# A change to a kernel

A Trainium2 kernel in raw Bass for eight cores. Each change is traced through the code before it is run; then its result is given, and at the end why.

## The inputs

From the reference program:

~~~python
kernel_name = 'mk_adj_resnorm_d1_adj_r2_5cf552'
_drawn_inputs = setup_inputs
def setup_inputs(seed: int=0):
    np.random.seed(seed)
    _w = jnp.asarray
    def _rec_inputs():
        import jax
        import jax.numpy as jnp
        _gk = jax.random.key(seed)
        x = 7.22e-05 + 1 * jax.random.normal(jax.random.fold_in(_gk, 1), (8, 1024, 512), jnp.float32)
        _a = jax.random.bernoulli(jax.random.fold_in(_gk, 2), 0.00390625, (1024, 1024))
        _a = jnp.logical_or(_a, jnp.eye(1024, dtype=bool))
        _af = _a.astype(jnp.float32)
        adj = _af
        return (x, adj)
    x, adj = _rec_inputs()
    def _L0_gnn_setup():
        import jax, jax.numpy as jnp
        import numpy as np
        EPS = 1e-08
        def _row_stochastic_causal(A, causal_mask):
            A = A * causal_mask
            deg = jnp.maximum(A.sum(axis=-1, keepdims=True), EPS)
            return A / deg
        key = jax.random.key(seed)
        k = jax.random.split(key, 5)
        B, N, D = (4, 1024, 512)
        s = 1.0 / np.sqrt(D)
        h = jax.random.normal(k[0], (B, N, D), dtype=jnp.float32)
        W_lang = jax.random.normal(k[1], (D, D), dtype=jnp.float32) * s
        W_grav = jax.random.normal(k[2], (D, D), dtype=jnp.float32) * s
        W_V = jax.random.normal(k[3], (D, D), dtype=jnp.float32) * s
        W_O = jax.random.normal(k[4], (D, D), dtype=jnp.float32) * s
        causal_mask = jnp.tril(jnp.ones((N, N), dtype=jnp.float32))
        gate_logit = jnp.zeros((), jnp.float32)
        log_sigma = jnp.zeros((), jnp.float32)
        return {'h': h, 'causal_mask': causal_mask, 'W_lang': W_lang, 'W_grav': W_grav, 'W_V': W_V, 'W_O': W_O, 'gate_logit': gate_logit, 'log_sigma': log_sigma}
    _L0_gnn_all = _L0_gnn_setup()
    _L0_gnn_in = {k: v for k, v in _L0_gnn_all.items() if k in ('W_lang', 'W_grav', 'W_V', 'W_O', 'gate_logit', 'log_sigma')}
    del _L0_gnn_all
    return {'x': x, 'adj': adj, 'L0_gnn_W_lang': _L0_gnn_in['W_lang'], 'L0_gnn_W_grav': _L0_gnn_in['W_grav'], 'L0_gnn_W_V': _L0_gnn_in['W_V'], 'L0_gnn_W_O': _L0_gnn_in['W_O'], 'L0_gnn_gate_logit': _L0_gnn_in['gate_logit'], 'L0_gnn_log_sigma': _L0_gnn_in['log_sigma']}
def setup_inputs(seed=0):
    import zlib
    import numpy as np
    out = dict(_drawn_inputs(seed))
    spreads = {}
    factors = {}
    for name, (base, spread) in spreads.items():
        noise = np.random.default_rng([zlib.crc32(name.encode()), seed]).standard_normal(out[name].shape)
        drawn = base * np.exp(spread * noise) if base else spread * noise
        out[name] = jnp.asarray(drawn.astype(out[name].dtype))
    for name, factor in factors.items():
        out[name] = (out[name] * factor).astype(out[name].dtype)
    return out
~~~

## The kernel

This version passes the check below. Parts that the changes do not touch are left out, as marked.

~~~python
from contextlib import ExitStack
import concourse.bass as bass
from concourse import mybir
P = 128
F32 = mybir.dt.float32
F16 = mybir.dt.float16
U32 = mybir.dt.uint32
ALU = mybir.AluOpType
ACT = mybir.ActivationFunctionType
AX_X = mybir.AxisListType.X
CORES = 8
EPS = 1e-8
# ... lines 13 to 16 left out
BANK = 512
BANKS = 8
DMA = 16
WARM_UP = 12
HI, LO = 0, 1
L, G = 0, 1
WL, WG, WV, WO, WVO = range(5)
def program(nc, x, xT, adj, WlT, Wg_blocks, Wv, WoT, gate_logit, log_sigma, y):
    N, D = x.shape
    NT = N // P
    DC = D // P
    HALVES = N // BANK
    UPPER = NT * (NT - 1) // 2
    DIAG = 2 * UPPER
    row_base = [sum(NT - 1 - r for r in range(i)) for i in range(NT)]
    HALF = NT // 2
    halves = [slice(h * BANK, (h + 1) * BANK) for h in range(HALVES)]
# ... lines 34 to 37 left out
    pieces_of = [[p for p, piece in enumerate(w_pieces) if piece[0] == n] for n in range(5)]
    setup_jobs = [("raw", (L, c, 0)) for c in range(DC)] + [("z", (L, c, 1)) for c in range(DC)]
    setup_jobs += [("z", (G, c, h)) for h in (1, 0) for c in range(DC)] + [("wvo", i) for i in range(DC)]
    SETUP = len(setup_jobs)
# ... lines 42 to 44 left out
    def zs_to(n):
        return min(n + 1, ZS)
    SETUP_BANKS = 7
    TOP_BANK = 7
    top_after = {11: "vo"}
    w_top_after = {8: (WV,), 9: (WO,)}
    scale_after = {11: ("vo", WV, WO + 1)}
    hi_after = {3: pieces_of[WG], 11: pieces_of[WV], 12: pieces_of[WO]}
    tops = {name: n + 1 for n, name in enumerate(("l", "x", "g", "vo", "wvo"))}
# ... lines 54 to 68 stand in the diff
    normalise_in_row = [()] * 5 + [(0,), (1,), (2,)]
    out_banks = [4, 5] * (NT // 2)
    def rest(in_row):
        return range(in_row[LAST][-1] + 1, NT)
    with ExitStack() as ctx:
        def sb(name, shape, dt=F32):
            return ctx.enter_context(nc.sbuf_tensor(name, shape, dt))
        def signal(name):
            return ctx.enter_context(nc.semaphore(name))
        banks = ctx.enter_context(nc.psum_tensor("banks", [P, BANKS, BANK], F32))
# ... lines 79 to 88 stand in the diff
        wvo = sb("wvo", [P, 2, DC, D], F16)
        ident = sb("ident", [P, P])
        xT32 = sb("xT32", [P, HALVES, DC, BANK])
        xs = sb("xs", [P, 2, DC, N], F16)
        z = [sb("zl", [P, 2, DC, N], F16), sb("zg", [P, 2, DC, N], F16)]
        vo = sb("vo", [P, 2, NT, D], F16)
        low_l = sb("low_l", [P, HALF * NT + HALF * HALF, P])
        low_g_late = sb("low_g_late", [P, HALF * HALF, P])
        acc = [sb("acc_l", [P, LAST, P]), sb("acc_g", [P, LAST, P])]
        rn_b = sb("rn_b", [P, N])
        nsq_b = sb("nsq_b", [P, N])
# ... lines 100 to 106 stand in the diff
        wscale = sb("wscale", [P, 5])
        wtmp = sb("wtmp", [P, 6])
        xpart = sb("xpart", [P, len(x_pieces)])
        xmax = sb("xmax", [P, 1])
        xtop = sb("xtop", [P, 1])
        sx = sb("sx", [P, 1])
        xtmp = sb("xtmp", [P, 1])
        fraw = sb("fraw", [P, 1])
        gate = sb("gate", [P, 1])
# ... lines 116 to 128 left out
        ones = sb("ones", [P, 1])
        coef = sb("coef", [P, NT, 2])
        stats = sb("stats", [P, NT, 2, 6])
        mv = sb("mv", [P, NT, 2])
        lnp = sb("lnp", [P, NT, 3])
        x_loaded = [signal(f"x_piece{n}_loaded") for n in range(len(x_pieces))]
        wl_loaded = [signal(f"wl{c}_loaded") for c in range(DC)]
        w_loaded = {n: [signal(f"w{n}_half{h}_loaded") for h in range(2)] for n in (WG, WV, WO)}
# ... lines 137 to 148 stand in the diff
        x_hi = [signal(f"x_half{h}_hi") for h in range(HALVES)]
        w_hi = signal("w_hi")
        scalars_exp = signal("scalars_exp")
        proj_hi = signal("proj_hi")
# ... lines 153 to 159 stand in the diff
        scale_ready = signal("scale_ready")
        w_lo = signal("w_lo")
        proj_drained = signal("proj_drained")
        gram_drained = [signal("gram_l_drained"), signal("gram_g_drained")]
        spread_read = signal("spread_read")
        sq_ready = signal("sq_ready")
        nsq_ready = signal("nsq_ready")
        rn_ready = signal("rn_ready")
        low_g_ready = signal("low_g_ready")
        row_g_ready = signal("row_g_ready")
        coef_ready = signal("coef_ready")
# ... lines 171 to 177 stand in the diff
        vec_link = signal("vec_link")
        ident_zero = signal("ident_zero")
        ident_ready = signal("ident_ready")
        halves_ready = signal("halves_ready")
        wl_scaled = signal("wl_scaled")
        wl_lo = signal("wl_lo")
        x_scaled = signal("x_scaled")
        x_lo = [signal(f"x_half{h}_lo") for h in range(HALVES)]
# ... lines 186 to 196 left out
        rows = flat(xs, "p h c n -> p (h c n)").bitcast(F32).rearrange("p (t d) -> p t d", t=NT)
# ... lines 198 to 204 left out
        def low_columns(k, i):
            runs = [(slice(0, min(i + 1, HALF)), low_blocks[k][0][:, i:min(i, HALF - 1) * NT + i + 1:NT, :])]
            if i >= HALF:
                runs.append((slice(HALF, i + 1),
                             low_blocks[k][1][:, i - HALF:(i - HALF) * HALF + i - HALF + 1:HALF, :]))
            return runs
        def low_diagonal(k):
            return [(slice(0, HALF), low_blocks[k][0][:, 0:(HALF - 1) * (NT + 1) + 1:NT + 1, :]),
                    (slice(HALF, NT), low_blocks[k][1][:, 0:HALF * HALF:HALF + 1, :])]
        def mask_up(i):
            return mask[:, row_base[i]:row_base[i] + LAST - i, :]
        def mask_low(i):
            return mask[:, UPPER + row_base[i]:UPPER + row_base[i] + LAST - i, :]
        def tiles(row):
            return row.rearrange("p (t q) -> p t q", q=P)
        def gram_cols(i):
            if i < HALF:
                return slice((i + 1) * P, N)
            start = (i + 1) % 2 * BANK
            return slice(start, start + (LAST - i) * P)
        low_l_flat = flat(low_l, "p s q -> p (s q)")
        w32 = [low_l_flat[:, n * DC * D:(n + 1) * DC * D].rearrange("p (c e) -> p c e", c=DC) for n in (WL, WG, WV)]
        w32 += [flat(vo, "p h t d -> p (h t d)").bitcast(F32)[:, 0:DC * D].rearrange("p (c e) -> p c e", c=DC),
                flat(low_g_late, "p s q -> p (s q)").rearrange("p (c e) -> p c e", c=DC)]
        def in_parts(t):
            return t.rearrange("p (h c e) -> p h c e", h=2, c=DC)
        wv_s = in_parts(low_l_flat.bitcast(F16)[:, 0:2 * DC * D])
        wo_s = in_parts(flat(vo, "p h t d -> p (h t d)")[:, 2 * DC * D:4 * DC * D])
        w_split = [wl, wg, wv_s, wo_s, wvo]
        kt = [flat(w, "p h c e -> p (h c e)").rearrange("p (s h t q) -> p s h t q", s=2, h=2, t=NT)[:, s]
              for w in (wl, wg) for s in range(2)]
        assert len(kt) == KT_SLOTS
        def kt_part(i, part, columns):
            return kt[i % KT_SLOTS][:, part, columns, :]
        last_in_bank = [max(n for n in range(SETUP) if n % SETUP_BANKS == b) for b in range(SETUP_BANKS)]
        def setup_bank(n):
            return banks[:, n % SETUP_BANKS, :]
        def z_part(k, part, c, h):
            return z[k][:, part, c, halves[h]]
        def top_ps(column):
            return banks[:, TOP_BANK, column * P:(column + 1) * P]
        y_rows = y.rearrange("(t p) d -> t p d", p=P)
        halves_of_d = [slice(0, D // 2), slice(D // 2, D)]
        last_out = [banks[:, out_banks[LAST], :], banks[:, 0, :]]
        block = ctx.enter_context(nc.Block())
        @block.sync
        def _(sp):
            for c in range(DC):
                sp.dma_start(w32[WL][:, c, :], WlT[c * P:(c + 1) * P, :]).then_inc(wl_loaded[c], DMA)
            sp.wait_ge(x_loaded[-2], DMA)
            for n, src in ((WG, Wg_blocks.rearrange("c p d e -> p c (d e)")),
                           (WV, Wv.rearrange("(c p) e -> p c e", p=P)), (WO, WoT.rearrange("(c p) e -> p c e", p=P))):
                for h in range(2):
                    chunks = slice(h * DC // 2, (h + 1) * DC // 2)
                    sp.dma_start(w32[n][:, chunks, :], src[:, chunks, :]).then_inc(w_loaded[n][h], DMA)
# ... lines 260 to 270 stand in the diff
            sp.wait_ge(y_stored, DMA * (NT + 1))
        @block.tensor
        def _(pe):
            def three_passes(out, left, right, done, x_half=None, w_part=None, right_part=None, between=None):
                passes = [(c, a, b) for a, b in ((HI, HI), (HI, LO), (LO, HI)) for c in range(DC)]
                if x_half is not None:
                    passes = [(c, a, b) for c in range(DC) for a, b in ((HI, HI), (LO, HI), (HI, LO))]
                for n, (c, a, b) in enumerate(passes):
                    if x_half is not None and a == HI:
                        pe.wait_ge((x_hi, x_lo)[b][x_half], c + 1)
                    if w_part is not None and (a, b) == (HI, HI) and c == 0:
                        pe.wait_ge(w_hi, w_part + 1)
                    if w_part is not None and (a, b) == (LO, HI) and c == 0:
# ... lines 284 to 286 left out
                    if between is not None:
                        between(n, len(passes))
                    last = nc.tensor.matmul(out, left(a, c), right(b, c), start=(n == 0), stop=(n == len(passes) - 1))
# ... lines 290 to 296 left out
            def v_job(t, between=None):
                if t < 2:
                    bank_free(last_in_bank[4 + t])
                else:
                    pe.wait_ge(proj_drained, ZS + t - 1)
                three_passes(proj[t % 2], lambda a, d: xs[:, a, d, t * P:(t + 1) * P],
                             lambda a, d: wvo[:, a, d, :], proj_ready, right_part=pieces_of[WVO][0] if t == 0 else None,
                             between=between)
            def spread(n, column, ready):
                pe.wait_ge(ready, 1)
                if n > 0:
                    pe.wait_ge(spread_read, HALVES * n)
                for h in range(HALVES):
                    for t in range(BANK // P):
                        col = column[:, h * BANK // P + t:h * BANK // P + t + 1]
                        last = nc.tensor.transpose(row_ps[h][:, t * P:(t + 1) * P], col.broadcast_to([P, P]), ident[:])
                    last.then_inc(spread_ready, 1)
            def gram_passes(pieces, tokens, k):
                for c in range(DC):
                    for n, (l, r) in enumerate(((HI, HI), (HI, LO), (LO, HI))):
# ... lines 317 to 320 left out
            def diagonal(k):
                for b in range(HALVES):
                    bank_free(last_in_bank[GRAM_BANKS[k] + b])
                for t in range(NT):
                    if k == G and t == NT - 2:
                        spread_top("wvo")
                    cols = slice(t * P, (t + 1) * P)
                    last = gram_passes([(cols, cols)], cols, k)
                last.then_inc(gram_ready[k], 1)
            def gram_row(i, k):
                pe.wait_ge(gram_drained[k], i + 1 if i < HALF else i)
                place = gram_cols(i)
                pieces = [(max(place.start, h * BANK), min(place.stop, (h + 1) * BANK)) for h in range(HALVES)]
                shift = (i + 1) * P - place.start
                gram_passes([(slice(a, e), slice(a + shift, e + shift)) for a, e in pieces if a < e],
                            slice(i * P, (i + 1) * P), k).then_inc(gram_ready[k], 1)
            def degrees(i):
                if i == 0:
                    pe.wait_ge(low_l_ready, 1)
                    pe.wait_ge(low_g_ready, 1)
                    pe.wait_ge(spread_read, 2 * HALVES)
# ... lines 342 to 378 stand in the diff
                    last = nc.tensor.matmul(out, left[:, a, j, :], vo[:, b, j, cols],
                                            start=(n == 0), stop=(n == len(passes) - 1))
                last.then_inc(out_ready, 1)
            def out_row(i, between=None):
                pe.wait_ge(proj_drained, ZS + NT)
                before = [r for r in range(i) if out_banks[r] == out_banks[i]]
                if before:
                    pe.wait_ge(out_drained, before[-1] + 1)
                if i < LAST:
                    out_product(i, banks[:, out_banks[i], :], slice(0, D), between)
                else:
                    pe.wait_ge(gram_drained[G], NT)
                    for part in range(2):
                        out_product(i, last_out[part][:, 0:D // 2], halves_of_d[part])
            def left_first_half():
                for d in range(DC):
                    pe.wait_ge(wl_loaded[d], DMA)
                    pe.wait_ge(x_loaded[d], DMA)
                    for c in range(DC):
                        last = nc.tensor.matmul(setup_bank(c), w32[WL][:, d, c * P:(c + 1) * P], xT32[:, 0, d, :],
                                                start=(d == 0), stop=(d == DC - 1))
                        if d == DC - 1:
                            last.then_inc(proj_ready, 1)
# ... lines 402 to 405 left out
            def left_second_half():
                for d in range(DC):
                    for n, (a, b) in enumerate(((HI, HI), (LO, HI), (HI, LO))):
                        if b == HI:
                            pe.wait_ge((w_hi, wl_lo)[a], d + 1)
                        if a == HI:
                            pe.wait_ge((x_hi, x_lo)[b][1], d + 1)
                        for c in range(DC):
# ... lines 414 to 418 left out
                            if d == DC - 1 and n == 2:
                                last.then_inc(proj_ready, 1)
                        if (d, n) == (2, 0):
                            spread_top("g")
            def z_job(n, k, c, h):
                x_half = h if n == G_FROM + DC else None
                w_part = pieces_of[WG][c // 2] if n < G_FROM + DC else None
                three_passes(setup_bank(n), lambda a, d: wg[:, a, c, d * P:(d + 1) * P],
                             lambda a, d: xs[:, a, d, halves[h]], proj_ready, x_half=x_half, w_part=w_part)
            maxima_of = {"l": wmax[:, WL:WL + 1], "x": xmax[:], "g": wmax[:, WG:WG + 1], "vo": wmax[:, WV:WO + 1],
                         "wvo": wmax[:, WVO:WVO + 1]}
            def spread_top(name):
                maxima = maxima_of[name]
                pe.wait_ge(top_found, tops[name])
                for column in range(maxima.shape[1]):
                    last = nc.tensor.transpose(top_ps(column), maxima[:, column:column + 1].broadcast_to([P, P]), ident[:])
                last.then_inc(top_spread, 1)
            pe.wait_ge(ident_ready, 1)
            for n in range(WARM_UP):
                nc.tensor.transpose(row_ps[0][:, n % (BANK // P) * P:(n % (BANK // P) + 1) * P], ident[:], ident[:])
            left_first_half()
            left_second_half()
            for n, (what, job) in enumerate(setup_jobs):
# ... lines 442 to 444 left out
                if what == "wvo":
                    if job == 0:
                        pe.wait_ge(w_lo, pieces_of[WO][-1] - DC + 1)
                    three_passes(setup_bank(n), lambda a, c: wv_s[:, a, c, job * P:(job + 1) * P],
                                 lambda a, c: wo_s[:, a, c, :], proj_ready)
                else:
                    z_job(n, *job)
                if n in top_after:
                    spread_top(top_after[n])
            pe.wait_ge(proj_drained, ZS)
            diagonal(G)
            diagonal(L)
            spread(0, nsq, nsq_ready)
            for t in range(V_FIRST):
                v_job(t)
# ... lines 460 to 484 stand in the diff
        def _(act):
            for n, (h, c0, c1) in enumerate(x_pieces):
                nc.scalar.dma_start(xT32[:, h, c0:c1, :], xT[h, :, c0:c1, :]).then_inc(x_loaded[n], DMA)
            def split_x(h, c):
                scale = sx[:] if h == 1 else 1.0
                nc.scalar.activation(xs[:, HI, c, halves[h]], xT32[:, h, c, :], ACT.Identity,
                                     scale=scale).then_inc(x_hi[h], 1)
            def split_w(piece):
                n, c0, c1 = w_pieces[piece]
                nc.scalar.activation(w_split[n][:, HI, c0:c1, :], w32[n][:, c0:c1, :], ACT.Identity,
                                     scale=wscale[:, n:n + 1]).then_inc(w_hi, 1)
            def z_hi(n, job):
                act.wait_ge(proj_ready, n + 1)
                if n < RAW:
                    last = nc.scalar.activation(z_part(job[0], HI, *job[1:]), setup_bank(n), ACT.Identity, scale=fraw[:])
                else:
                    last = nc.scalar.copy(z_part(job[0], HI, *job[1:]), setup_bank(n))
# ... lines 502 to 506 left out
            for n, (what, job) in enumerate(setup_jobs):
                if n < RAW:
                    split_x(1, n)
                if what == "wvo":
                    act.wait_ge(proj_ready, n + 1)
                    nc.scalar.copy(w32[WVO][:, job, :], setup_bank(n)).then_inc(proj_hi, 1)
                else:
                    z_hi(n, job)
# ... lines 515 to 523 left out
                if n == G_FROM:
                    act.wait_ge(scalars_loaded, 2 * DMA)
                    nc.scalar.activation(gtmp[:, 0:1], gate[:], ACT.Exp, scale=-1.0)
                    nc.scalar.activation(gtmp[:, 1:2], lsig[:], ACT.Exp).then_inc(scalars_exp, 1)
            def v_hi(t):
                act.wait_ge(proj_ready, SETUP + t + 1)
                nc.scalar.copy(vo[:, HI, t, :], proj[t % 2]).then_inc(proj_hi, 1)
            def diagonal_exponents():
                act.wait_ge(gram_drained[G], 1)
                for _, run in low_diagonal(G):
                    last = nc.scalar.activation(run, run, ACT.Exp, scale=bc[:, 3:4])
                last.then_inc(exp_done, 1)
            def exponent(i):
                act.wait_ge(gram_drained[G], i + 2)
                part = e_row[:, i % 2, 0:(LAST - i) * P]
                nc.scalar.activation(part, part, ACT.Exp, scale=bc[:, 3:4]).then_inc(exp_done, 1)
            def scale_exponent(i):
                act.wait_ge(coef_ready, i + 1)
                part = e_row[:, i % 2, 0:(LAST - i) * P]
                nc.scalar.activation(part, part, ACT.Identity, scale=coef[:, i, G:G + 1]).then_inc(e_scaled, 1)
            def copy_coef(i):
# ... lines 545 to 560 stand in the diff
                for columns, run in low_columns(L, i):
                    last = nc.scalar.copy(kt_part(i, HI, columns), run)
                last.then_inc(low_hi, 1)
            def normalise(i):
                act.wait_ge(ln_ready, i + 1)
                nc.scalar.activation(rows[:, i, :], rows[:, i, :], ACT.Identity, scale=lnp[:, i, 1:2],
                                     bias=lnp[:, i, 2:3]).then_inc(y_ready, 1)
            act.wait_ge(scale_ready, scales["wvo"])
            split_w(pieces_of[WVO][0])
            v_hi(0)
            v_hi(1)
            diagonal_exponents()
# ... lines 573 to 591 stand in the diff
                    normalise(r)
            low_column(LAST)
            for r in rest(normalise_in_row)[:-1]:
                normalise(r)
        @block.vector
        def _(dve):
            links = [0]
            def link(ins):
# ... lines 600 to 615 left out
            def x_top_piece(n):
                h, c0, c1 = x_pieces[n]
                dve.wait_ge(x_loaded[n], DMA)
# ... lines 619 to 623 left out
            def w_top_half(n, h):
                dve.wait_ge(w_loaded[n][h], DMA)
                return top_of(wpart[:, n % 3, h:h + 1],
                              w32[n][:, h * DC // 2:(h + 1) * DC // 2, :].rearrange("p c e -> p (c e)"))
            def w_scale(name, n0, n1):
                cols = slice(n0, n1)
# ... lines 630 to 632 left out
            def split_w(piece):
                dve.wait_ge(w_hi, piece + 1)
                n, c0, c1 = w_pieces[piece]
                nc.vector.scalar_tensor_tensor(w_split[n][:, LO, c0:c1, :], w32[n][:, c0:c1, :], wscale[:, n:n + 1],
                                               w_split[n][:, HI, c0:c1, :], ALU.mult, ALU.subtract).then_inc(w_lo, 1)
            def z_lo(n, job):
                dve.wait_ge(proj_hi, n + 1)
                lo, hi = z_part(job[0], LO, *job[1:]), z_part(job[0], HI, *job[1:])
                if n < RAW:
                    last = nc.vector.scalar_tensor_tensor(lo, setup_bank(n), fraw[:], hi, ALU.mult, ALU.subtract)
                else:
                    last = nc.vector.tensor_tensor(lo, setup_bank(n), hi, ALU.subtract)
                last.then_inc(proj_drained, 1)
            def split_x(c):
                dve.wait_ge(x_hi[1], c + 1)
                nc.vector.scalar_tensor_tensor(xs[:, LO, c, halves[1]], xT32[:, 1, c, :], sx[:], xs[:, HI, c, halves[1]],
                                               ALU.mult, ALU.subtract).then_inc(x_lo[1], 1)
            dve.wait_ge(ident_ready, 1)
            for c in range(DC):
                dve.wait_ge(wl_loaded[c], DMA)
# ... lines 653 to 677 left out
            for n, (what, job) in enumerate(setup_jobs):
                if n < RAW:
                    continue
                if what != "wvo":
                    z_lo(n, job)
# ... lines 683 to 699 left out
                if what == "wvo":
                    dve.wait_ge(proj_hi, n + 1)
                    last = top_of(wpart[:, WVO % 3, job:job + 1], w32[WVO][:, job, :])
# ... lines 703 to 715 left out
            def squares(k, scratch):
                dve.wait_ge(gram_ready[k], 1)
                prod = tiles(scratch[:].rearrange("p s n -> p (s n)")[:, 0:N])
                eye = ident[:].unsqueeze(1).broadcast_to([P, NT, P])
                link(nc.vector.tensor_tensor(prod, tiles(gram[k]), eye, ALU.mult))
                return nc.vector.tensor_reduce(sq[:, k, :], prod, AX_X, ALU.add)
            def unspread(n, to):
                for h in range(HALVES):
                    dve.wait_ge(spread_ready, HALVES * n + h + 1)
                    nc.vector.tensor_copy(to[:, h * BANK:(h + 1) * BANK], row_ps[h]).then_inc(spread_read, 1)
            def v_lo(t):
                dve.wait_ge(proj_hi, SETUP + t + 1)
                nc.vector.tensor_tensor(vo[:, LO, t, :], proj[t % 2], vo[:, HI, t, :],
                                        ALU.subtract).then_inc(proj_drained, 1)
            def low_l_diagonal():
                for t, run in low_diagonal(L):
                    last = nc.vector.scalar_tensor_tensor(run, tiles(gram[L])[:, t, :], 0.0,
                                                          mask[:, DIAG + t.start:DIAG + t.stop, :], ALU.max, ALU.mult)
                last.then_inc(gram_drained[L], 1)
            def diagonal_distances():
                for t, run in low_diagonal(G):
                    for n in range(HALF):
                        i = t.start + n
                        last = nc.vector.scalar_tensor_tensor(run[:, n, :], gram[G][:, i * P:(i + 1) * P], nsq[:, i:i + 1],
                                                              nsq_b[:, i * P:(i + 1) * P], ALU.add, ALU.add)
                last.then_inc(gram_drained[G], 1)
            def low_g_diagonal():
                dve.wait_ge(exp_done, 1)
                for t, run in low_diagonal(G):
# ... lines 745 to 747 left out
            def distances(i):
                dve.wait_ge(gram_ready[G], i + 2)
                nc.vector.scalar_tensor_tensor(e_row[:, i % 2, 0:(LAST - i) * P], gram[G][:, gram_cols(i)], nsq[:, i:i + 1],
                                               nsq_b[:, (i + 1) * P:], ALU.add, ALU.add).then_inc(gram_drained[G], 1)
            def mask_g(i):
                dve.wait_ge(exp_done, i + 2)
                row = tiles(e_row[:, i % 2, 0:(LAST - i) * P])
                nc.vector.scalar_tensor_tensor(low_row(G, i), row, 1.0, mask_low(i), ALU.min,
                                               ALU.mult).then_inc(low_g_ready, 1)
                nc.vector.scalar_tensor_tensor(row, row, 1.0, mask_up(i), ALU.min, ALU.mult,
                                               accum_out=row_deg[:, i, G:G + 1]).then_inc(row_g_ready, 1)
            def mask_l(i):
                dve.wait_ge(gram_ready[L], i + 2)
                dve.wait_ge(rmask_ready, i + 1)
                row = tiles(gram[L][:, gram_cols(i)])
                nc.vector.scalar_tensor_tensor(tiles(a_row[:, i % 2, 0:(LAST - i) * P]), row, 0.0,
                                               tiles(rmask[:, 0:(LAST - i) * P]), ALU.max, ALU.mult,
                                               accum_out=row_deg[:, i, L:L + 1])
                nc.vector.scalar_tensor_tensor(low_row(L, i), row, 0.0, mask_low(i), ALU.max,
                                               ALU.mult).then_inc(gram_drained[L], 1)
            def coefficients(i):
                if i < LAST:
                    dve.wait_ge(gram_drained[L], i + 2)
                    dve.wait_ge(row_g_ready, i + 1)
                dve.wait_ge(deg_ready, i + 1)
                for k in (L, G):
                    last = nc.vector.tensor_scalar(total[:, i, k:k + 1], deg_ps[:, k:k + 1], row_deg[:, i, k:k + 1],
                                                   floor[:, i, k:k + 1], ALU.add, ALU.max)
                link(last)
                link(nc.vector.reciprocal(dinv_ps, total[:, i, :]))
                nc.vector.tensor_tensor(coef[:, i, :], dinv_ps, fixed[:, 0:2], ALU.mult).then_inc(coef_ready, 1)
            def form_k(i):
                dve.wait_ge(e_scaled, i + 1)
# ... lines 781 to 796 stand in the diff
                dve.wait_ge(low_l_scaled, i + 1)
                dve.wait_ge(low_g_scaled, i + 1)
                for (_, run), (_, other) in zip(low_columns(L, i), low_columns(G, i)):
                    last = nc.vector.tensor_tensor(run, run, other, ALU.add)
                last.then_inc(low_added, 1)
            def residual(i):
                parts = [(banks[:, out_banks[i], :], slice(0, D))]
                if i == LAST:
                    parts = [(last_out[n][:, 0:D // 2], halves_of_d[n]) for n in range(2)]
                if i == 0:
                    dve.wait_ge(rows_loaded, DMA)
                for n, (src, cols) in enumerate(parts):
                    dve.wait_ge(out_ready, i + n + 1)
                    nc.vector.scalar_tensor_tensor(rows[:, i, cols], src, bc[:, 4:5], rows[:, i, cols],
                                                   ALU.mult, ALU.add).then_inc(out_drained, 1)
                    dve.wait_ge(out_drained, i + n + 1)
                    last = nc.vector.bn_stats(stats[:, i, n, :], rows[:, i, cols])
# ... lines 814 to 818 left out
            link(squares(G, e_row))
            nc.vector.tensor_scalar(nsq[:], sq[:, G, :], -0.5, None, ALU.mult).then_inc(nsq_ready, 1)
            dve.wait_ge(nsq_ready, 1)
            split_w(pieces_of[WVO][0])
            squares(L, a_row).then_inc(sq_ready, 1)
            low_l_diagonal()
            unspread(0, nsq_b)
            dve.wait_ge(spread_read, HALVES)
# ... lines 827 to 832 left out
            nc.vector.tensor_scalar(floor[:, :, L], norm[:], EPS, None, ALU.mult)
            v_lo(1)
            low_g_diagonal()
            v_lo(2)
            distances(0)
            unspread(1, rn_b)
            mask_g(0)
            for i in range(NT):
# ... lines 841 to 848 stand in the diff
                    distances(i + 1)
                if i < LAST:
                    form_k(i)
                if i + 1 < LAST:
# ... lines 853 to 864 stand in the diff
            add_low(LAST)
            for r in rest(residual_in_row):
                residual(r)
            dve.wait_ge(ln_ready, NT)
            for cols in halves_of_d:
                nc.vector.tensor_scalar(rows[:, LAST, cols], rows[:, LAST, cols], mv[:, LAST, 0:1], lnp[:, LAST, 1:2],
                                        ALU.subtract, ALU.mult).then_inc(y_half_ready, 1)
        @block.gpsimd
        def _(pool):
            nc.gpsimd.memset(ident[:], 0.0).then_inc(ident_zero, 1)
# ... lines 875 to 877 left out
            nc.gpsimd.memset(row_deg[:, LAST, :], 0.0)
            nc.gpsimd.memset(mhalf[:], -0.5).then_inc(halves_ready, 1)
            pool.wait_ge(ident_zero, 1)
            nc.gpsimd.affine_select(out=ident[:], in_=ident[:], compare_op=ALU.not_equal, fill=1.0, base=0,
# ... lines 882 to 886 left out
            for c in range(DC):
                pool.wait_ge(wl_scaled, c + 1)
                pool.wait_ge(w_hi, pieces_of[WL][c] + 1)
                nc.gpsimd.tensor_tensor(wl[:, LO, c, :], w32[WVO][:, c, :], wl[:, HI, c, :],
                                        ALU.subtract).then_inc(wl_lo, 1)
            pool.wait_ge(proj_ready, RAW)
# ... lines 893 to 896 left out
            for c in range(DC):
                pool.wait_ge(x_scaled, c + 1)
                pool.wait_ge(x_hi[0], c + 1)
                nc.gpsimd.tensor_tensor(xs[:, LO, c, halves[0]], xT32[:, 0, c, :], xs[:, HI, c, halves[0]],
                                        ALU.subtract).then_inc(x_lo[0], 1)
            pool.wait_ge(mask_loaded, DMA)
# ... lines 903 to 907 left out
            def masked_norms(i):
                pool.wait_ge(gram_drained[L], i + 1)
                row = slice(0, (LAST - i) * P)
                nc.gpsimd.tensor_tensor(rmask[:, row], mask_up(i).rearrange("p t q -> p (t q)"), rn_b[:, (i + 1) * P:],
                                        ALU.mult).then_inc(rmask_ready, 1)
            def low_l_norms(i):
                pool.wait_ge(gram_drained[L], i + 2)
                row = low_row(L, i)
                nc.gpsimd.tensor_scalar(row, row, rn[:, i:i + 1], 1.0, ALU.mult, ALU.mult).then_inc(low_l_ready, 1)
            def accumulate(i, k):
                pool.wait_ge((low_l_ready, low_g_ready)[k], i + 2)
                if i == 0:
                    for t, run in low_diagonal(k):
                        cols = slice(max(t.start, 1), t.stop)
                        last = nc.gpsimd.tensor_tensor(acc[k][:, cols.start - 1:cols.stop - 1, :],
                                                       low_blocks[k][0][:, cols, :], run[:, cols.start - t.start:, :], ALU.add)
                else:
                    pool.wait_ge(acc_ready[k], i)
                    last = nc.gpsimd.tensor_tensor(acc[k][:, i:, :], acc[k][:, i:, :], low_row(k, i), ALU.add)
                last.then_inc(acc_ready[k], 1)
# ... lines 928 to 934 stand in the diff
                pool.wait_ge(low_hi, i + 1)
                for columns, run in low_columns(L, i):
                    last = nc.gpsimd.tensor_tensor(kt_part(i, LO, columns), run, kt_part(i, HI, columns), ALU.subtract)
                last.then_inc(low_lo, 1)
            def layer_norm(i):
                pool.wait_ge(mv_ready, i + 1)
                nc.gpsimd.tensor_scalar(lnp[:, i, 0:1], mv[:, i, 1:2], LN_EPS, 1.0, ALU.add,
                                        ALU.mult).then_inc(pool_link, 1)
                pool.wait_ge(pool_link, 2 * i + 1)
                power = nc.gpsimd.tensor_tensor(lnp[:, i, 1:2], lnp[:, i, 0:1], mhalf[:], ALU.pow)
                if i == LAST:
# ... lines 946 to 954 left out
            nc.gpsimd.tensor_tensor(norm[:], sq[:, L, :], half[:], ALU.pow).then_inc(norm_ready, 1)
            pool.wait_ge(gram_drained[L], 1)
            pool.wait_ge(rn_ready, 1)
            for t, run in low_diagonal(L):
                last = nc.gpsimd.tensor_tensor(run, run, rn[:, t].unsqueeze(2).broadcast_to([P, HALF, P]), ALU.mult)
            last.then_inc(low_l_ready, 1)
            pool.wait_ge(spread_read, 2 * HALVES)
            masked_norms(0)
            accumulate(0, G)
            for i in range(NT):
                if i + 1 < LAST:
                    masked_norms(i + 1)
                if i < LAST:
                    low_l_norms(i)
                    accumulate(i, L)
                if i + 1 < LAST:
                    accumulate(i + 1, G)
# ... lines 972 to 976 left out
            split_low(LAST)
            for r in rest(residual_in_row):
                layer_norm(r)
def kernel(x, adj, L0_gnn_W_lang, L0_gnn_W_grav, L0_gnn_W_V, L0_gnn_W_O, L0_gnn_gate_logit, L0_gnn_log_sigma):
# ... lines 981 to 984 left out
    B, N, D = x.shape
# ... lines 986 to 988 left out
    NT = N // P
    tiles = np.asarray(adj).reshape(NT, P, NT, P).transpose(0, 2, 1, 3)
    pairs = [(i, j) for i in range(NT) for j in range(i + 1, NT)]
    adj_tiles = np.ascontiguousarray(np.stack(
        [tiles[i, j] for i, j in pairs] + [tiles[j, i].T for i, j in pairs] + [tiles[i, i].T for i in range(NT)], axis=1))
# ... lines 994 to 1002 left out
    per_core = [{
        "x": np.ascontiguousarray(x[core]),
        "xT": np.ascontiguousarray(x[core].reshape(N // BANK, BANK, D // P, P).transpose(0, 3, 2, 1)),
# ... lines 1006 to 1010 left out
    y = nc.dram_tensor("y", (N, D), F32, kind="ExternalOutput").ap()
# ... lines 1012 to 1014 left out
~~~

## The check

Each version is built for the chip and then run in the instruction-level simulator with its race detector on. The run must end, and the outputs must be finite and agree with the reference within bounds. A version can fail by a data race, a semaphore race, a deadlock, NaN or inf, wrong values, a read of memory that it has not written, or a refusal by the build. The simulator fills memory that was never written with NaN and refuses most reads of bytes that still belong to an earlier tile.

## Change 1, to the kernel above

~~~diff
--- before.py
+++ after.py
@@ -54,15 +54,9 @@
     scales = tops
     LAST = NT - 1
     GRAM_BANKS = (2, 0)
-    turn_jobs = [(i, j, min(j + BANK // P, NT)) for i in range(LAST) for j in range(i + 1, NT, BANK // P)]
-    turns_of = [[n for n, job in enumerate(turn_jobs) if job[0] == i] for i in range(NT)]
-    def late_turns(i):
-        return turns_of[i - 1][1:] if i > 0 else []
-    def turns_to(i):
-        return sum(len(turns) for turns in turns_of[:i + 1])
     V_FIRST = 3
-    v_before_turn = [(3,), (5,)] + [()] * (NT - 2)
-    v_around_turn = [(4,), (6,), (7,)] + [()] * (NT - 3)
+    v_before = [(3,), (5,)] + [()] * (NT - 2)
+    v_around = [(4,), (6,), (7,)] + [()] * (NT - 3)
     KT_SLOTS = 4
     out_in_row = [()] * 3 + [(0,), (1,), (2,), (3,), (4,)]
     residual_in_row = [()] * 4 + [(0,), (1,), (2,), (3,)]
@@ -79,10 +73,9 @@
         gram = [banks[:, b:b + 2, :].rearrange("p b n -> p (b n)") for b in GRAM_BANKS]
         proj = [banks[:, 4, :], banks[:, 5, :]]
         row_ps = [banks[:, 6, :], banks[:, 7, :]]
-        turn_ps = banks[:, 6, :]
-        deg_ps = banks[:, 7, 0:2]
-        dinv_ps = banks[:, 7, 2:4]
-        spread_ps = banks[:, 7, 2 * P:4 * P]
+        deg_ps = banks[:, 6, 0:2]
+        dinv_ps = banks[:, 6, 2:4]
+        spread_ps = banks[:, 7, 0:2 * P]
         mask = sb("mask", [P, NT * NT, P])
         wl = sb("wl", [P, 2, DC, D], F16)
         wg = sb("wg", [P, 2, DC, D], F16)
@@ -100,7 +93,8 @@
         rmask = sb("rmask", [P, N - P])
         a_row = sb("a_row", [P, 2, N - P])
         e_row = sb("e_row", [P, 2, N - P])
-        coef_b = sb("coef_b", [P, 2, 2, P])
+        coef_b = sb("coef_b", [P, 2, P])
+        k_row = sb("k_row", [P, 2, N - P], F16)
         wpart = sb("wpart", [P, 3, DC])
         wmax = sb("wmax", [P, 5])
         wtop = sb("wtop", [P, 5])
@@ -137,12 +131,12 @@
         scalars_loaded = signal("scalars_loaded")
         mask_loaded = signal("mask_loaded")
         rows_loaded = signal("rows_loaded")
+        turned = [[signal(f"row{i}_{part}_turned") for i in range(LAST)] for part in ("hi", "lo")]
         y_stored = signal("y_stored")
         proj_ready = signal("proj_ready")
         top_spread = signal("top_spread")
         gram_ready = [signal("gram_l_ready"), signal("gram_g_ready")]
         spread_ready = signal("spread_ready")
-        turn_ready = signal("turn_ready")
         deg_ready = signal("deg_ready")
         coef_spread = signal("coef_spread")
         out_ready = signal("out_ready")
@@ -153,7 +147,7 @@
         exp_done = signal("exp_done")
         e_scaled = signal("e_scaled")
         coef_b_ready = signal("coef_b_ready")
-        turn_hi = signal("turn_hi")
+        k_hi_ready = signal("k_hi_ready")
         low_hi = signal("low_hi")
         y_ready = signal("y_ready")
         top_found = signal("top_found")
@@ -171,7 +165,7 @@
         low_l_scaled = signal("low_l_scaled")
         low_added = signal("low_added")
         k_formed = signal("k_formed")
-        turn_drained = signal("turn_drained")
+        k_lo_ready = signal("k_lo_ready")
         out_drained = signal("out_drained")
         mv_ready = signal("mv_ready")
         y_half_ready = signal("y_half_ready")
@@ -260,11 +254,23 @@
             sp.dma_start(gate[:], gate_logit.broadcast_to([P, 1])).then_inc(scalars_loaded, DMA)
             sp.dma_start(lsig[:], log_sigma.broadcast_to([P, 1])).then_inc(scalars_loaded, DMA)
             sp.dma_start(mask[:], adj).then_inc(mask_loaded, DMA)
-            sp.wait_ge(proj_ready, SETUP + NT)
-            sp.dma_start(rows, x.rearrange("(t p) d -> p t d", p=P)).then_inc(rows_loaded, DMA)
-            for i in range(LAST):
+            def turn(i, part):
+                sp.wait_ge((k_hi_ready, k_lo_ready)[part], i + 1)
+                if i >= KT_SLOTS:
+                    sp.wait_ge(out_ready, i - KT_SLOTS + 1)
+                sp.dma_start_transpose(kt_part(i, part, slice(i + 1, NT)),
+                                       k_row[:, part, 0:(LAST - i) * P]).then_inc(turned[part][i], DMA)
+            def store(i):
                 sp.wait_ge(y_ready, i + 1)
                 sp.dma_start(y_rows[i], rows[:, i, :]).then_inc(y_stored, DMA)
+            for i in range(NT):
+                if i < LAST:
+                    turn(i, HI)
+                    turn(i, LO)
+                for r in normalise_in_row[i]:
+                    store(r)
+            for r in rest(normalise_in_row)[:-1]:
+                store(r)
             for n, cols in enumerate(halves_of_d):
                 sp.wait_ge(y_half_ready, n + 1)
                 sp.dma_start(y_rows[LAST][:, cols], rows[:, LAST, cols]).then_inc(y_stored, DMA)
@@ -342,37 +348,31 @@
                 else:
                     for k in (L, G):
                         pe.wait_ge(acc_ready[k], i)
-                    pe.wait_ge(coef_b_ready, i)
+                    pe.wait_ge(coef_ready, i)
                 for k in (L, G):
                     tile = acc[k][:, i - 1, :] if i > 0 else low_blocks[k][0][:, 0, :]
                     last = nc.tensor.matmul(deg_ps[:, k:k + 1], tile, ones[:], start=True, stop=True)
                 last.then_inc(deg_ready, 1)
             def spread_coef(i):
                 pe.wait_ge(coef_ready, i + 1)
+                if i > 0:
+                    pe.wait_ge(coef_b_ready, i)
+                    pe.wait_ge(low_l_scaled, i)
                 for k in (L, G):
                     last = nc.tensor.transpose(spread_ps[:, k * P:(k + 1) * P],
                                                coef[:, i, k:k + 1].broadcast_to([P, P]), ident[:])
                 last.then_inc(coef_spread, 1)
-            def turn(n):
-                i, start, end = turn_jobs[n]
-                pe.wait_ge(k_formed, i + 1)
-                if n > 0:
-                    pe.wait_ge(turn_drained, n)
-                else:
-                    pe.wait_ge(spread_read, 2 * HALVES)
-                for j in range(start, end):
-                    last = nc.tensor.transpose(turn_ps[:, (j - start) * P:(j - start + 1) * P],
-                                               a_row[:, i % 2, (j - i - 1) * P:(j - i) * P], ident[:])
-                last.then_inc(turn_ready, 1)
             def out_product(i, out, cols, between=None):
                 left = kt[i % KT_SLOTS]
                 passes = [(j, a, b) for a, b in ((HI, HI), (HI, LO), (LO, HI)) for j in range(NT)]
                 for n, (j, a, b) in enumerate(passes):
                     if n == 0:
-                        pe.wait_ge(turn_hi, turns_to(i))
+                        if i < LAST:
+                            pe.wait_ge(turned[HI][i], DMA)
                         pe.wait_ge(low_hi, i + 1)
                     if n == 2 * NT:
-                        pe.wait_ge(turn_drained, turns_to(i))
+                        if i < LAST:
+                            pe.wait_ge(turned[LO][i], DMA)
                         pe.wait_ge(low_lo, i + 1)
                     if between is not None:
                         between(n, len(passes))
@@ -460,25 +460,20 @@
             gram_row(0, G)
             spread(1, rn, rn_ready)
             for i in range(NT):
-                def turning(n, passes):
+                def spreading(n, passes):
                     if n == passes // 2:
                         spread_coef(i)
-                    if n == 3 * passes // 4:
-                        for first in turns_of[i][:1]:
-                            turn(first)
                 if i < LAST:
                     gram_row(i, L)
-                for n in late_turns(i):
-                    turn(n)
                 degrees(i)
                 if i + 1 < LAST:
                     gram_row(i + 1, G)
-                for t in v_before_turn[i]:
+                for t in v_before[i]:
                     v_job(t)
-                for t in v_around_turn[i]:
-                    v_job(t, between=turning)
+                for t in v_around[i]:
+                    v_job(t, between=spreading)
                 for r in out_in_row[i]:
-                    out_row(r, between=turning)
+                    out_row(r, between=spreading)
             for r in rest(out_in_row):
                 out_row(r)
         @block.scalar
@@ -545,16 +540,16 @@
                 act.wait_ge(coef_spread, i + 1)
                 if i >= 2:
                     act.wait_ge(low_added, i - 1)
-                nc.scalar.copy(coef_b[:, i % 2].rearrange("p k q -> p (k q)"), spread_ps).then_inc(coef_b_ready, 1)
+                nc.scalar.copy(coef_b[:, i % 2, :], spread_ps[:, G * P:(G + 1) * P]).then_inc(coef_b_ready, 1)
             def slot_free(i):
                 if i >= KT_SLOTS:
                     act.wait_ge(out_ready, i - KT_SLOTS + 1)
-            def turned(n):
-                i, start, end = turn_jobs[n]
-                slot_free(i)
-                act.wait_ge(turn_ready, n + 1)
-                nc.scalar.copy(kt_part(i, HI, slice(start, end)),
-                               tiles(turn_ps[:, 0:(end - start) * P])).then_inc(turn_hi, 1)
+            def row_hi(i):
+                act.wait_ge(k_formed, i + 1)
+                if i > 0:
+                    act.wait_ge(turned[HI][i - 1], DMA)
+                part = slice(0, (LAST - i) * P)
+                nc.scalar.copy(k_row[:, HI, part], a_row[:, i % 2, part]).then_inc(k_hi_ready, 1)
             def low_column(i):
                 slot_free(i)
                 act.wait_ge(low_added, i + 1)
@@ -573,19 +568,19 @@
             v_hi(2)
             exponent(0)
             for i in range(NT):
-                for n in late_turns(i):
-                    turned(n)
                 if i < LAST:
                     scale_exponent(i)
                 if i + 1 < LAST:
                     exponent(i + 1)
-                for t in v_before_turn[i]:
+                if i < LAST:
+                    row_hi(i)
+                for t in v_before[i]:
                     v_hi(t)
                 copy_coef(i)
-                for n in turns_of[i][:1]:
-                    turned(n)
-                for t in v_around_turn[i]:
+                for t in v_around[i]:
                     v_hi(t)
+                    if t == LAST:
+                        nc.scalar.dma_start(rows, x.rearrange("(t p) d -> p t d", p=P)).then_inc(rows_loaded, DMA)
                 if i > 0:
                     low_column(i - 1)
                 for r in normalise_in_row[i]:
@@ -781,16 +776,18 @@
                 part = slice(0, (LAST - i) * P)
                 nc.vector.scalar_tensor_tensor(a_row[:, i % 2, part], a_row[:, i % 2, part], coef[:, i, L:L + 1],
                                                e_row[:, i % 2, part], ALU.mult, ALU.add).then_inc(k_formed, 1)
-            def turned(n):
-                i, start, end = turn_jobs[n]
-                dve.wait_ge(turn_hi, n + 1)
-                nc.vector.tensor_tensor(kt_part(i, LO, slice(start, end)), tiles(turn_ps[:, 0:(end - start) * P]),
-                                        kt_part(i, HI, slice(start, end)), ALU.subtract).then_inc(turn_drained, 1)
+            def row_lo(i):
+                dve.wait_ge(k_hi_ready, i + 1)
+                if i > 0:
+                    dve.wait_ge(turned[LO][i - 1], DMA)
+                part = slice(0, (LAST - i) * P)
+                nc.vector.tensor_tensor(k_row[:, LO, part], a_row[:, i % 2, part], k_row[:, HI, part],
+                                        ALU.subtract).then_inc(k_lo_ready, 1)
             def scale_low(i):
                 dve.wait_ge(low_l_ready, i + 1)
                 dve.wait_ge(coef_b_ready, i + 1)
                 for t, run in low_columns(L, i):
-                    factor = coef_b[:, i % 2, L, :].unsqueeze(1).broadcast_to([P, t.stop - t.start, P])
+                    factor = spread_ps[:, L * P:(L + 1) * P].unsqueeze(1).broadcast_to([P, t.stop - t.start, P])
                     last = nc.vector.tensor_tensor(run, run, factor, ALU.mult)
                 last.then_inc(low_l_scaled, 1)
             def add_low(i):
@@ -841,8 +838,6 @@
                 if i < LAST:
                     mask_l(i)
                 coefficients(i)
-                for n in late_turns(i):
-                    turned(n)
                 for r in residual_in_row[i][:1]:
                     residual(r)
                 if i + 1 < LAST:
@@ -853,12 +848,12 @@
                     mask_g(i + 1)
                 if i > 0:
                     add_low(i - 1)
-                for t in v_before_turn[i]:
+                for t in v_before[i]:
                     v_lo(t)
-                for n in turns_of[i][:1]:
-                    turned(n)
+                if i < LAST:
+                    row_lo(i)
                 scale_low(i)
-                for t in v_around_turn[i]:
+                for t in v_around[i]:
                     v_lo(t)
                 for r in residual_in_row[i][1:]:
                     residual(r)
@@ -928,7 +923,7 @@
             def scale_low(i):
                 pool.wait_ge(coef_b_ready, i + 1)
                 for t, run in low_columns(G, i):
-                    factor = coef_b[:, i % 2, G, :].unsqueeze(1).broadcast_to([P, t.stop - t.start, P])
+                    factor = coef_b[:, i % 2, :].unsqueeze(1).broadcast_to([P, t.stop - t.start, P])
                     last = nc.gpsimd.tensor_tensor(run, run, factor, ALU.mult)
                 last.then_inc(low_g_scaled, 1)
             def split_low(i):
~~~

### Trace

1. The hunks, in order.
- Constants: the turn tables go; `v_before`/`v_around` keep the same tuples.
- PSUM: `deg_ps`, `dinv_ps` move to bank 6; `spread_ps` to bank 7, columns 0:256; `turn_ps` goes.
- SBUF: `coef_b` halves; `k_row` [P, 2, 896] F16 is new.
- Semaphores: 14 in `turned`, `k_hi_ready`, `k_lo_ready`; three turn semaphores go.
- SP: transposing DMAs into `kt`, stores interleaved; the `rows` load leaves.
- PE: new waits in `degrees`, `spread_coef`, `out_product`; `turn` goes.
- ACT: `copy_coef` copies G only, `row_hi`, and the `rows` load after `v_hi(7)`.
- DVE: `row_lo`; `scale_low` reads PSUM. Pool: `coef_b` loses an index.

2. Space. `coef_b` falls from 2048 to 1024 bytes per partition and `k_row` adds 2*896*2 = 3584, so growth is 2560. The large printed tensors: mask 32768; wl, wg, wvo 24576; ident 512; xT32 and xs 32768; zl and zg 32768; vo 16384; low_l 24576; low_g_late 8192; acc 7168; rn_b and nsq_b 8192; rmask 3584; a_row and e_row 14336; coef_b 1024; k_row 3584. Sum 210432. The usable limit, by the Trainium skill's page on SBUF, is about 208 KiB. That leaves about 2,400 for small tensors. The printed small ones come to roughly 800 bytes (`stats` 384, `lnp` 96, `coef` 64, the rest tens). Some are left out; of those named in the printed code, `row_deg`, `total`, `floor`, `sq`, `nsq` and `rn` are 32 to 64 bytes each. A narrow fit that cannot be added exactly.

3. Transposing DMA legality. `sp.dma_start_transpose(kt_part(i, part, slice(i + 1, NT)), k_row[:, part, 0:(LAST - i) * P])`: at i=0 the source is [128, 896] and the destination [128, 7, 128]; at i=3, [128, 512] to [128, 4, 128]; at i=6, [128, 128] to [128, 1, 128]. The Trainium skill's DMA page asks for a HWDGE queue, 2-byte elements, an SBUF destination, partitions in multiples of 16 and 32-byte alignment. All hold: F16, SP, 128 partitions, offsets in 256-byte tiles. The wanted values are out[p, t, q] = in[q, t*128 + p], block by block what PE transposes gave. The Trainium skill does not say how a 3-D destination is walked; the tile order here is the natural one.

4. Do two transposing streams overlap? All 14 transposes leave from SP, one stream; ACT's load of `rows` is plain. This closes the corruption that the same page warns of.

5. `k_row` has one buffer per part. Could `row_hi(1)` overwrite HI while something reads it? Readers are the DMA of row 0 and DVE's `row_lo(0)`. `act.wait_ge(turned[HI][i - 1], DMA)` closes the DMA. `act.wait_ge(k_formed, i + 1)` needs `form_k(1)`, which DVE runs after `row_lo(0)` on its FIFO queue. For LO, `dve.wait_ge(turned[LO][i - 1], DMA)` closes it. Each part and row has its own semaphore, reaching 16 once.

6. `a_row` slot reuse. Row 2's `mask_l` rewrites slot 0. ACT's read in `row_hi(0)` precedes `k_hi_ready` 1, on which `row_lo(0)` waited, and DVE is then past it. The same-engine read of `form_k`'s output in `row_lo` is covered by k_formed → ACT → k_hi_ready.

7. `kt` slots. Row 4 lands in slot 0: `sp.wait_ge(out_ready, i - KT_SLOTS + 1)` is out_ready 1, after `out_row(0)`. Row 6 needs 3. Columns i+1..7 are disjoint from ACT and Pool's 0..i. The first writes over wl and wg follow `k_formed`, long after the z jobs' matmuls. On PE, HI is awaited at n=0 and LO at n=16, where a becomes LO; row 7 has no turned part and its eight columns all come from `low_column(7)` and `split_low(7)`.

8. Bank 6. `degrees(0)` waits spread_read 4, so both `unspread(1)` reads ended. For i>0, `pe.wait_ge(coef_ready, i)` follows the last `dinv_ps` read of `coefficients(i-1)`. No other engine uses bank 6 then, since `turn_ps` is gone.

9. Bank 7. `spread_coef(0)` waits coef_ready 1, behind spread_read 4. ACT reads G columns, then raises coef_b_ready; DVE's `scale_low(0)` waits coef_b_ready 1 before reading the L columns, so the two readers never overlap. `spread_coef(1)` waits coef_b_ready 1 and low_l_scaled 1; at i=7 both counts are 7. The tensor_tensor takes one PSUM input, which is legal. `coef_b` slot reuse at row 2 still waits low_added 1, past Pool's read.

10. `rows` aliases `xs`. Does the ACT load come too early? It follows `v_hi(7)`, in trip 2, which waits `proj_ready` SETUP+8, the same count SP used; all `xs` readers on PE are done. DVE's rows_loaded wait remains.

11. Deadlock, trip 0. PE: gram_row(0,L), degrees(0), gram_row(1,G), v_job(3), v_job(4) with spread_coef(0). DVE: mask_l(0), coefficients(0), distances(1), form_k(0), mask_g(1), v_lo(3), row_lo(0), scale_low(0), v_lo(4). ACT: scale_exponent(0), exponent(1), row_hi(0), v_hi(3), copy_coef(0), v_hi(4). form_k(0) needs only e_scaled 1; exponent(1) needs gram_drained[G] 3 from distances(1), which precedes form_k. v_job(4) needs v_lo(2), before the loop. No cycle.

12. Middle and last trips. Trip 4: spread_coef(4) inside `out_row(1)` needs coef_ready 5 and low_l_scaled 4, from DVE trips 4 and 3; `residual(0)` needs `out_row(0)` of PE trip 3. Trip 5: row_hi(5) needs turned[HI][4], behind out_ready 1. SP issues turn(5) before `store(0)`, whose `normalise(0)` ends ACT trip 5. turn(6) needs out_ready 3 from PE trip 5, whose own inputs are rows 2 and coefficients(5). In trip 7 out_row(4) holds spread_coef(7), needing low_l_scaled 7 from trip 6. Stores count 7 + 2 = 9 = NT + 1.

13. Weighing. Every reuse meets a wait, and no cycle appears. The riskiest new access is `row_hi` overwriting single-buffered `k_row` under the DMA, closed by `act.wait_ge(turned[HI][i - 1], DMA)`. What remains is the narrow space and the builder's handling of the 3-D transpose. A pass is forecast.

Verdict before the run: it passes the check (chance of passing: 77 in 100).

### Result

The version failed with a data race.

~~~text
PsumBankConflict: PSUM bank conflict (core 0): PE WRITE(banks) and the earlier DVE READ(banks) both use PSUM bank 1, partitions 0-31, and nothing orders them: the earlier instruction is DVE instruction #154 and engine PE is only synchronized with DVE instructions through #153.
Prior Instruction I-1839 : DVE TensorScalarPtr wait:S[gram_g_ready]>=5 out=[dt.float32@e_row_set+896:[[1792, 128], [1, 512]]] in=[dt.float32@banks_set+512:[[4096, 128], [1, 512]], dt.float32@nsq_set+3:[[8, 128], [1, 1]], dt.float32@nsq_b_set+512:[[1024, 128], [1, 512]]] op0=AluOpType.add reverse0=False op1=AluOpType.add reverse1=False apply_transpose=False is_tensor_scalar_addr=False is_scalar_tensor_tensor=True is_tensor_tensor_scan=False negate_second_output=False  update:S[gram_g_drained]++1
Current Instruction I-939 :  PE Matmult wait:S[gram_g_drained]>=4 out=[dt.float32@banks_set+512:[[4096, 128], [1, 384]]] in=[dt.float16@zg_set+640:[[8192, 128], [1, 384]], dt.float16@zg_set+512:[[8192, 128], [1, 128]]] start_tensor_calc=True stop_tensor_calc=False tile_size=(128, 128) tile_position=(0, 0) 
~~~

## Trying a fix

The earlier line is `distances(3)`: it waits `gram_g_ready` 5, reads bank 1 (512 columns) and raises `gram_g_drained` to 5. The current line is `gram_row(4, G)`: `gram_cols(4)` starts at 512, so it writes 384 columns of bank 1, yet waits only for 4, `distances(2)`. Before the change, `turn` for row 2's late job ran first in PE trip 3 and waited `k_formed` 3, raised by `form_k(2)` after `distances(3)`. Removing `for n in late_turns(i):` with `turn(n)` lost that order; `degrees(3)` now reaches only `coefficients(2)`. PE needs count 5. The row wait in `gram_row` names the reuse itself. Rows 5 and 6 are sound: their banks' last readers are `distances(2)` and `distances(4)`. Row 4 of L needs `mask_l(3)`, already behind `spread_coef(3)`; the same edit states it.

~~~diff
--- before.py
+++ after.py
@@ -335,5 +335,5 @@
                 last.then_inc(gram_ready[k], 1)
             def gram_row(i, k):
-                pe.wait_ge(gram_drained[k], i + 1 if i < HALF else i)
+                pe.wait_ge(gram_drained[k], i + 1 if i <= HALF else i)
                 place = gram_cols(i)
                 pieces = [(max(place.start, h * BANK), min(place.stop, (h + 1) * BANK)) for h in range(HALVES)]
~~~

`gram_row(4, G)` now follows `distances(3)`, which needs only `gram_row(3, G)` from PE trip 2 and DVE work before it, so no cycle forms. For L, `mask_l(3)` is already required by `coefficients(3)` in trip 3. No space or semaphore is added. Left over are faults this one hid: another order that came through `k_formed`, the `rows` load on ACT, or the tile order of the transposing DMA. The recount finds none, so a pass is likelier. Chance of passing: 82 in 100.

The patched version passed the check.

The pass confirms that waiting for `distances(3)` closes the conflict; the patched version was not run on a chip. It cures the fault, keeps the whole change, and gives up no overlap that the passing kernel had. On L the higher count repeats an order that `coef_ready` already gives, and no run tested it alone. "Removing `for n in late_turns(i):` with `turn(n)` lost that order" is incomplete: row 2's first `turn`, in PE trip 2, had already waited `k_formed` 3, and `coef_b_ready` 3 gave the order as well. Nor did the late job run first in PE trip 3: `gram_row(3, L)` comes before it, which leaves the order before `gram_row(4, G)` unchanged.

## Why change 1 failed

In the passing kernel more than one chain protected the bank. `turn` waited `k_formed`, first for row 2's first job inside `v_job(7)`. Separately, `pe.wait_ge(coef_b_ready, i)` in `degrees(3)` followed `copy_coef(2)`, which ACT runs after `exponent(3)`, and that waits for `distances(3)`. Either would have been enough, so the change had to break both. It deletes `turn` and moves the `coef_b_ready` wait into `spread_coef`, which PE runs for row 3 only after `gram_row(4, G)`. The `coef_ready` wait put in its place is raised too early on DVE.

The deciding rule is the bank conflict, shared by the Trainium skill's PSUM page: a TensorE write against a VectorE read in one bank and quadrant raises an error and corrupts the read. Here even the bytes overlap, so a chip can be harmed when the timing meets.

The trace in hindsight. Step 8 holds for bank 6 but was too narrow. It tested `pe.wait_ge(coef_ready, i)` in `degrees` only for bank 6 and never asked what the replaced `coef_b_ready` wait had also ordered. The removed `turn` got the same treatment: no step listed its `k_formed` wait. `gram_row`, unchanged, was named only in step 11's order of trip 0, and its banks and its wait were never tested, so step 13's "Every reuse meets a wait" was unchecked for gram banks 0 to 3, and it is false: the reuse of bank 1 by `gram_row(4, G)` meets no wait for `distances(3)`.

Two printed lines showed it beforehand: `pe.wait_ge(gram_drained[k], i + 1 if i < HALF else i)` and `start = (i + 1) % 2 * BANK`, run for i = 4 against row 3. The patched version changes the first of them. Step 2's listed sum recounts to 210432.

To carry over. When a change drops a cross-engine wait or replaces it with an earlier signal, recompute what that wait had proved for the unchanged instructions behind it on the same engine, and test each PSUM bank or buffer they rewrite against its last reader on another engine.
